# A change to a kernel

A Trainium2 kernel in raw Bass. Each change is traced through the code before it is run; then its result is given, and at the end why.

## The inputs

From the reference program:

~~~python
kernel_name = 'mk_metaformer_d1_conv_nchw256_r2_66d7ad'
_drawn_inputs = setup_inputs
def setup_inputs(seed: int=0):
    np.random.seed(seed)
    _w = jnp.asarray
    def _rec_inputs():
        import jax
        import jax.numpy as jnp
        _gk = jax.random.key(seed)
        x = -0.000125 + 0.9999 * jax.random.normal(jax.random.fold_in(_gk, 1), (32, 128, 32, 32), jnp.float32)
        return x
    x = _rec_inputs()
    def _L0_conv_setup():
        import jax, jax.numpy as jnp
        from jax import lax
        import numpy as np
        K = 3
        PAD = 1
        STRIDE = 1
        key = jax.random.key(seed)
        ks = jax.random.split(key, 6)
        b, c, h, w = (32, 128, 32, 32)
        dim = 128
        x = jax.random.normal(ks[0], (b, c, h, w), dtype=jnp.float32)
        w1 = jax.random.normal(ks[1], (dim * K * K, dim), dtype=jnp.float32) * 0.02
        b1 = jax.random.normal(ks[2], (dim * K * K,), dtype=jnp.float32) * 0.02
        w2 = jax.random.normal(ks[3], (dim * K * K, dim), dtype=jnp.float32) * 0.02
        b2 = jax.random.normal(ks[4], (dim * K * K,), dtype=jnp.float32) * 0.02
        bias = jnp.zeros((dim,), dtype=jnp.float32)
        return {'x': x, 'w1': w1, 'b1': b1, 'w2': w2, 'b2': b2, 'bias': bias}
    _L0_conv_all = _L0_conv_setup()
    _L0_conv_in = {k: v for k, v in _L0_conv_all.items() if k in ('w1', 'b1', 'w2', 'b2', 'bias')}
    del _L0_conv_all
    def _L0_ffn_setup():
        import jax, jax.numpy as jnp
        import numpy as np
        TOP_K = 2
        key = jax.random.key(seed)
        ks = jax.random.split(key, 4)
        B, L, D, H, E = (8, 2048, 128, 512, 8)
        s = 0.02
        return {'x': jax.random.normal(ks[0], (B, L, D), jnp.float32), 'Wg': jax.random.normal(ks[1], (D, E), jnp.float32) * s, 'bg': jnp.zeros((E,), jnp.float32), 'W1': jax.random.normal(ks[2], (E, D, H), jnp.float32) * s, 'b1': jnp.zeros((E, H), jnp.float32), 'W2': jax.random.normal(ks[3], (E, H, D), jnp.float32) * s, 'b2': jnp.zeros((E, D), jnp.float32)}
    _L0_ffn_all = _L0_ffn_setup()
    _L0_ffn_in = {k: v for k, v in _L0_ffn_all.items() if k in ('Wg', 'bg', 'W1', 'b1', 'W2', 'b2')}
    del _L0_ffn_all
    return {'x': x, 'L0_conv_w1': _L0_conv_in['w1'], 'L0_conv_b1': _L0_conv_in['b1'], 'L0_conv_w2': _L0_conv_in['w2'], 'L0_conv_b2': _L0_conv_in['b2'], 'L0_conv_bias': _L0_conv_in['bias'], 'L0_ffn_Wg': _L0_ffn_in['Wg'], 'L0_ffn_bg': _L0_ffn_in['bg'], 'L0_ffn_W1': _L0_ffn_in['W1'], 'L0_ffn_b1': _L0_ffn_in['b1'], 'L0_ffn_W2': _L0_ffn_in['W2'], 'L0_ffn_b2': _L0_ffn_in['b2']}
def setup_inputs(seed=0):
    import zlib
    import numpy as np
    out = dict(_drawn_inputs(seed))
    spreads = {'L0_conv_bias': (0.0, 0.33),
     'L0_ffn_bg': (0.0, 0.741),
     'L0_ffn_b1': (0.0, 0.8),
     'L0_ffn_b2': (0.0, 0.467)}
    factors = {'L0_ffn_Wg': 3.31, 'L0_ffn_W1': 6.1, 'L0_ffn_W2': 5.562}
    for name, (base, spread) in spreads.items():
        noise = np.random.default_rng([zlib.crc32(name.encode()), seed]).standard_normal(out[name].shape)
        drawn = base * np.exp(spread * noise) if base else spread * noise
        out[name] = jnp.asarray(drawn.astype(out[name].dtype))
    for name, factor in factors.items():
        out[name] = (out[name] * factor).astype(out[name].dtype)
    return out
~~~

## The kernel

This version passes the check below. Parts that the changes do not touch are left out, as marked.

~~~python
from contextlib import ExitStack
import concourse.bass as bass
from concourse import mybir
ALU = mybir.AluOpType
ACT = mybir.ActivationFunctionType
AX_X = mybir.AxisListType.X
F32 = mybir.dt.float32
F16 = mybir.dt.float16
BF16 = mybir.dt.bfloat16
I32 = mybir.dt.int32
U32 = mybir.dt.uint32
P = 128
# ... lines 13 to 19 left out
class Chain:
    def __init__(self, eng, sem, per_round):
        self.eng, self.sem, self.per_round, self.base, self.n = eng, sem, per_round, 0, 0
    def begin(self, n):
        self.base, self.n = n * self.per_round, 0
    def begin_at(self, base):
        self.base, self.n = base, 0
    def mark(self, ins):
        self.n += 1
        ins.then_inc(self.sem, 1)
    def wait(self):
        self.eng.wait_ge(self.sem, self.base + self.n)
    def link(self, ins):
        self.mark(ins)
        self.wait()
    def end(self):
        assert self.n == self.per_round, (self.n, self.per_round)
def conv_moe_block(nc, x, conv_w1, conv_b1, conv_w2, conv_b2, conv_bias, Wg, bg, W1, b1, W2, b2, out):
    NIMG, C, HH, WW = x.shape
    PIX = HH * WW
    NBLK = PIX // P
    NTOK = NIMG * PIX
    E, D, H = W1.shape
# ... lines 43 to 46 left out
    NU, NB2 = NIMG // 2, 2 * NBLK
# ... lines 48 to 53 left out
    DVE_TAPS = [k for k in range(TAPS) if k not in PE_TAPS]
    taps_pe = (PE_TAPS + (MORE,), PE_TAPS)
    taps_dve = ([k for k in DVE_TAPS if k != MORE], DVE_TAPS)
    NPAIR = E * (E - 1) // 2
# ... lines 58 to 61 left out
    NREG = max(NUP, NPAIR - NUP)
    T = 2 * P
    TB = T // P
    CAP = NTOK + 2 * T
    OFF = [a * (2 * E - a - 1) // 2 for a in range(E - 1)]
    NT = (NTOK + NPAIR * (T - 1)) // T
    NT_COLS = -(-NT // P)
    KS = 32
    QF = (NIMG // 2) * KS
# ... lines 71 to 74 left out
    assert NT + QF < JUMP
    assert 4 * NBLK == KS and KS >= NPAIR and PIX == 4 * QTR
    RW = D + 5
    W_LO, W_HI, ID, NMR, RSTD = range(D, D + 5)
    O_1H, O_1L, O_2, O_B2 = 0, H, 2 * H, 4 * H
    EW = 4 * H + D
    RING = 12
# ... lines 82 to 87 stand in the diff
    x_v = x.rearrange("n c h w -> n c (h w)")
    out_v = out.rearrange("n c h w -> n c (h w)")
    row = lambda v, n: v.rearrange("(a n) -> a n", a=1)
    with ExitStack() as ctx:
        def sb(name, shape, dt=F32, held=ctx):
            return held.enter_context(nc.sbuf_tensor(name, shape, dt))
        def psum(name, cols):
            return ctx.enter_context(nc.psum_tensor(name, [P, cols], F32))
        def sem(name):
            return ctx.enter_context(nc.semaphore(name))
# ... lines 98 to 100 left out
        ident = sb("ident", [P, P])
# ... lines 102 to 107 left out
        pair_base = sb("pair_base", [P, NPAIR])
        tile_no = sb("tile_no", [P, NT_COLS])
        pad_rows = sb("pad_rows", [P, TB, RW])
# ... lines 111 to 130 left out
        psA = psum("psA", 1024)
# ... lines 132 to 135 left out
        R_CNT, R_TAP = NB2 * NPAIR, (NB2 + 1) * NPAIR
        assert R_TAP + 4 * TAPS <= 512 and NB2 * G <= 512
        psVar, psConv = psV[:, 0:HALF], psV[:, HALF:2 * HALF]
        s_load = sem("weights_loaded")
        s_stage = sem("stage_loaded")
        s_const = sem("constants_made")
        s_ones, s_centre = sem("ones_made"), sem("centre_w_made")
        s_high2 = sem("w2_high")
        s_b2, s_b1 = sem("b2_loaded"), sem("b1_negated")
        s_high, s_low = sem("weights_high"), sem("weights_low")
        s_shift = sem("w1_centred")
        s_setup_pe = sem("setup_products")
        s_setup_act, s_setup_low = sem("setup_act"), sem("setup_low")
        pool16_ready = sem("pool16_ready")
        s_setup_dve = sem("setup_dve")
        x_in = [sem(f"x_in{j}") for j in range(4)]
        xc_ready, sq_ready, var_ready, ln_ready, sd_ready = map(sem, ("xc_ready", "sq_ready", "var_ready", "ln_ready", "sd_ready"))
        l_ready, sum_ready = sem("l_ready"), sem("sum_ready")
        tap_ready, z_ready, ez_ready, taps_ready, diag_ready, conv_ready = map(
            sem, ("tap_ready", "z_ready", "ez_ready", "taps_ready", "diag_ready", "conv_ready"))
        cv_ready, x_used, x1_ready = map(sem, ("cv_ready", "x_used", "x1_ready"))
        tok_ready, stat_ready, ssq_ready, tln_ready, rstd_ready, kept = map(
            sem, ("tok_ready", "stat_ready", "ssq_ready", "tln_ready", "rstd_ready", "kept"))
        lg_ready, gap_ready, e2_ready, pairs_ready, rank_ready, idx_ready = map(
            sem, ("lg_ready", "gap_ready", "e2_ready", "pairs_ready", "rank_ready", "idx_ready"))
        rank_read, routed_ready = sem("rank_read"), sem("routed_ready")
        rows_out = [sem(f"rows_out{j}") for j in range(5)]
        ch_tap, ch_win, ch4, chb = map(sem, ("dve_tap_logits", "dve_window", "dve_s4", "dve_b"))
        tab_ready, tab_turned, tab_in, padded, need_ready = map(sem, ("tab_ready", "tab_turned", "tab_in", "padded", "need_ready"))
        row_in = [sem(f"row_in{r}") for r in range(RING)]
        y_out = [sem(f"y_out{r}") for r in range(RING)]
        xn_done, row_seen = sem("xn_done"), sem("row_seen")
        xT_ready, xh_done, xl_done, h_ready, g_done, hi_dve, hi_act, lo_done, y_ready, ya_done, yt_done = map(
            sem, ("xT_ready", "xh_done", "xl_done", "h_ready", "g_done", "hi_dve", "hi_act", "lo_done", "y_ready",
                  "ya_done", "yt_done"))
        ye_in = [sem(f"ye_in{j}") for j in range(4)]
        yT_ready, o_ready = sem("yT_ready"), sem("o_ready")
        o_out = [sem(f"o_out{j}") for j in range(4)]
        yq_in = [sem(f"yq_in{c}") for c in range(4)]
        oq_out = [sem(f"oq_out{c}") for c in range(4)]
        oq_done = sem("oq_done")
# ... lines 177 to 183 left out
        rstd, nmr = ([sb(f"{n}{p}", [P, NB2]) for p in range(2)] for n in ("rstd", "nmr"))
        lg, lg2, eq, sc, m1h, m2h, mh = (sb(n, [P, NB2, E]) for n in ("lg", "lg2", "eq", "sc", "m1h", "m2h", "mh"))
        m1, m2, s1, s2, gap, den, wa, flag, idf = (sb(n, [P, NB2]) for n in ("m1", "m2", "s1", "s2", "gap", "den", "wa", "flag", "idf"))
        gaps, e2 = (sb(n, [P, NB2, 2]) for n in ("gaps", "e2"))
        pairs = sb("pairs", [P, NB2, NPAIR], BF16)
        by2, by4, by8, by16 = (sb(f"pairs_by{n}", [P, NB2 // n, NPAIR], BF16) for n in (2, 4, 8, 16))
        pos = sb("pos", [P, NB2, NPAIR])
        hist = sb("hist", [P, (NU + 1) * NPAIR])
        idx = [sb(f"idx{p}", [P, NB2], I32) for p in range(3)]
        zero28 = sb("zero28", [P, NPAIR])
        cw_flat = cw[:, :, :].rearrange("p a k -> p (a k)")
        up_to, new, tend, jump = (cw_flat[:, a:a + n] for a, n in ((0, QF + KS), (QF + KS, QF), (2 * QF + KS, QF), (3 * QF + KS, QF)))
        base_i = sb("base_i", [P, NPAIR], I32)
        tp, tst, trow, ta, tb_, tt1, down_, tq, over = (sb(n, [P, NT_COLS]) for n in ("tp", "tst", "trow", "ta", "tb", "tt1", "grows_down", "queue_at", "over"))
        tq_i = sb("tq_i", [P, NT_COLS], I32)
        past = sb("past", [P, NT_COLS, E - 2])
        off_k, off_step = sb("off_k", [P, E - 2]), sb("off_step", [P, E - 2])
        tab = sb("tab", [1, NT_COLS * P], I32)
        need = sb("need", [1, 2], I32)
        tab_off = sb("tab_off", [1, NT_COLS * P * 2], I32)
        phase_a = ExitStack()
        xb = [sb(f"xb{j}", [P, PIX], held=phase_a) for j in range(4)]
        sq = sb("sq", [P, PIX], held=phase_a)
        lnv = sb("lnv", [P, PIX], held=phase_a)
        sd = sb("sd", [P, PIX], held=phase_a)
        seen, spare = lnv[:, 0:NU * NPAIR], lnv[:, QF:QF + NU * NPAIR].bitcast(I32)
        sel = lnv[:, QF:2 * QF]
        lp = [sb(f"lp{j}", [P, PH, PW], held=phase_a) for j in range(4)]
        x1 = [sb(f"x1_{j}", [P, PIX], held=phase_a) for j in range(4)]
        diag = [sb(f"diag{k}", [P, len(taps_pe[k]), P], held=phase_a) for k in range(2)]
        cv = [sb(f"cv{k}", [P, PIX], held=phase_a) for k in range(2)]
        rows = [sb(f"rows{p}", [P, NB2, RW], held=phase_a) for p in range(3)]
        turn_w = sb("turn_w", [P, P + G], held=phase_a)
# ... lines 217 to 222 stand in the diff
        xh = [sb(f"xh{q}", [P, T], F16) for q in range(4)]
        xl = [sb(f"xl{q}", [P, T], F16) for q in range(4)]
        g = [sb(f"g{side}", [P, HS * T]) for side in range(2)]
        gh = [[sb(f"gh{side}{q}", [P, HS * T], F16) for q in range(2)] for side in range(2)]
        gl = [[sb(f"gl{side}{q}", [P, HS * T], F16) for q in range(2)] for side in range(2)]
        ya = [sb(f"ya{q}", [P, TB, 2 * D]) for q in range(4)]
        yt = [sb(f"yt{r}", [P, TB, D]) for r in range(RING)]
        yq = [sb(f"yq{c}", [P, 2, D]) for c in range(4)]
        oq = [sb(f"oq{c}", [P, QTR]) for c in range(4)]
        ye = [sb(f"ye{j}", [P, NBLK, D]) for j in range(4)]
# ... lines 233 to 236 left out
        spread = lambda t: t[:, :].unsqueeze(2).broadcast_to([P, NB2, E])
        per_blk = lambda t, n: t[:, :].unsqueeze(1).broadcast_to([P, NB2, n])
        FIRST, LAST = 6, NU - 2
        class Step:
# ... lines 241 to 243 left out
            def on(self, stage):
                return not self.fixed or 0 <= 2 * self.t + self.r - (stage - 1) < NU
# ... lines 246 to 257 left out
        LAST_STEPS = [Step(s // 2, s % 2) for s in range(NU, NU + 3)]
# ... lines 259 to 275 left out
        def pad(eng, k):
# ... lines 277 to 283 left out
            eng.dma_start(rows_dram[bass.ds(first, T), :].rearrange("(p b) f -> p b f", b=TB), pad_rows[:, :, :]).then_inc(padded, 16)
        block = ctx.enter_context(nc.Block())
        @block.sync
        def _(sp):
            for free in oq_out:
                sp.sem_inc(free, 16)
            sp.sem_inc(oq_done, 2)
            def load(n, q):
                sp.dma_start(xb[q][:, :], x_v[n] if isinstance(n, int) else x_v[bass.ds(n, 1)].rearrange("a c m -> (a c) m")).then_inc(x_in[q], 16)
# ... lines 293 to 301 left out
            ):
                sp.dma_start(dst, src).then_inc(s_load, 16)
            for j in range(1, 4):
                load(j, j)
            sp.dma_start(stage_2, W2.rearrange("e (s p) d -> p e s d", p=P)).then_inc(s_stage, 16)
            sp.wait_ge(s_const, 1)
            b2_flat = b2.rearrange("(a e) d -> a (e d)", a=1)
            sp.dma_start(b2st[0:1, :], b2_flat).then_inc(s_b2, 16)
            sp.dma_start(b2st[32:33, :], b2_flat).then_inc(s_b2, 16)
            sp.wait_ge(s_low, 1)
            sp.dma_start(stage_1, W1.rearrange("e d h -> d e h")).then_inc(s_stage, 16)
            with sp.Fori(0, NIMG // 4 - 1, 1) as t:
                for j in range(4):
                    sp.wait_ge(x_used, 4 * t + j + 1)
                    load(4 * t + j + 4, j)
            sp.wait_ge(tab_ready, 1)
            for k in range(NPAIR // 2 + 1):
                pad(sp, k)
            sp.wait_ge(tab_in, 1)
            for j, turns in enumerate((NU // 2, NU // 2, NU // 2 - 1, NU // 2 - 1)):
                sp.wait_ge(rows_out[j], 16 * NBLK * turns)
            sp.wait_ge(need_ready, 1)
            need_rows = sp.value_load(need[0:1, 0:1], min_val=16, max_val=16 * NB2)
            need_pads = sp.value_load(need[0:1, 1:2], min_val=16, max_val=16 * (NPAIR + 1))
            def load_rows(first, r):
                sp.dma_start(rt[r][:, :, :], rows_dram[bass.ds(first, T), :].rearrange("(p b) f -> p b f", b=TB)).then_inc(row_in[r], 16)
            def load_quarter(c, n):
                sp.dma_start(yq[c][:, :, :], y_img[bass.ds(n, 1), :, 2 * c:2 * c + 2, :].rearrange("a p b d -> (a p) b d")).then_inc(yq_in[c], 16)
            def store_quarter(c, n):
                sp.dma_start(out_v[bass.ds(n, 1), :, c * QTR:(c + 1) * QTR].rearrange("a c m -> (a c) m"), oq[c][:, :]).then_inc(oq_out[c], 16)
            def load_image(n):
                j = n % 4
                sp.dma_start(ye[j][:, :, :], y_img[n]).then_inc(ye_in[j], 16)
            def turnover(j, r, t):
                if not isinstance(j, int) or j < NT:
                    first = sp.value_load(tab[0:1, j:j + 1] if isinstance(j, int) else tab[0:1, bass.ds(j, 1)], min_val=0, max_val=NREG * CAP)
                sp.wait_ge(y_out[r], 16 * TB * t)
# ... lines 339 to 342 left out
                if not isinstance(j, int) or 0 <= j - lag < NQ:
                    sp.wait_ge(oq_done, j - lag + 3)
                    store_quarter(c, n)
                c, n = (r - Q_SP) % 4, 3 * t + (r - Q_SP) // 4
                if not isinstance(j, int) or 0 <= j - Q_SP < NQ:
                    if not isinstance(j, int) or j - Q_SP >= 4:
                        sp.wait_ge(xT_ready, j - Q_SP + Q_PE)
                    load_quarter(c, n)
            for r in range(RING):
                first = sp.value_load(tab[0:1, r:r + 1], min_val=0, max_val=NREG * CAP)
# ... lines 353 to 361 stand in the diff
                    sp.wait_ge(y_out[r], 16 * TB * t)
                    load_rows(first, r)
            for j in range(Q_SP, Q_SP + RING):
                turnover(j, j % RING, j // RING)
            with sp.Fori(Q_SP // RING + 1, ROUNDS, 1) as t:
                for r in range(RING):
                    turnover(RING * t + r, r, t)
            for j in range(RING * ROUNDS, NT + RING):
                turnover(j, j % RING, j // RING)
                if j - RING == NT - 1 - NB2 // TB:
# ... lines 372 to 375 left out
            for j in range(4):
                sp.wait_ge(o_out[j], 16)
                sp.wait_ge(oq_out[j], 16 + 16 * (NQ // 4))
        @block.gpsimd
        def _(pool):
            gp = nc.gpsimd
            gp.memset(ones[:, :], 1.0)
            gp.memset(mean_w[:, :], 1.0 / C)
            gp.memset(eps_c[:, :], LN_C_EPS).then_inc(s_ones, 1)
            pool.wait_ge(s_ones, 1)
            gp.affine_select(out=ident[:, :], in_=ones[:, :], compare_op=ALU.is_equal, fill=0.0, base=0,
                             pattern=[[-1, P]], channel_multiplier=1).then_inc(s_ones, 1)
            gp.memset(b2st[:, :], 0.0).then_inc(s_const, 1)
            for j in range(4):
                gp.memset(lp[j][:, :, :], 0.0)
            gp.memset(ones_b[:, :], 1.0)
# ... lines 392 to 397 stand in the diff
            for p, pair in enumerate((0, 1, NU - 1)):
                gp.iota(rows[p][:, :, ID].rearrange("p (k b) -> p k b", k=2).bitcast(I32), [[PIX, 2], [1, NBLK]], base=(2 * pair - 4) * PIX,
                        channel_multiplier=NBLK)
            gp.memset(pad_rows[:, :, :], 0.0)
            gp.iota(desc[:, :], [[-1, E]], base=E, channel_multiplier=0, allow_small_or_imprecise_dtypes=True)
            gp.iota(tile_no[:, :], [[P, NT_COLS]], base=0, channel_multiplier=1, allow_small_or_imprecise_dtypes=True)
            gp.iota(pair_base[:, :], [[1, NPAIR]], base=0, channel_multiplier=0,
                    allow_small_or_imprecise_dtypes=True).then_inc(s_const, 1)
            pool.wait_ge(s_const, 2)
            gp.iota(pad_rows[:, :, ID].bitcast(I32), [[0, TB]], base=NTOK, channel_multiplier=1)
            gp.affine_select(out=tri[:, :], in_=ones[:, :], compare_op=ALU.is_gt, fill=0.0, base=0,
                             pattern=[[1, P]], channel_multiplier=-1).then_inc(s_const, 1)
# ... lines 410 to 414 left out
            def scatter(p):
# ... lines 416 to 420 left out
                for b in range(NB2):
                    gp.indirect_dma_start(rows_dram, bass.IndirectOffsetOnAxis(ap=idx[p][:, b:b + 1].bitcast(U32), axis=0),
                                          rows[p][:, b, :], None).then_inc(rows_out[2 * p + b // NBLK if p < 2 else 4], 16)
            with pool.Fori(0, NU // 2 - 1, 1) as t:
# ... lines 425 to 428 left out
            def normalise(j, r, t):
                q = r % 4
                pool.wait_ge(row_in[r % RING], 16 * (t + r // RING + 1))
                if not isinstance(j, int) or j >= 4:
                    pool.wait_ge(xT_ready, j - 3)
                pool.sem_inc(row_seen, 1)
                for b in range(TB):
                    last = gp.tensor_scalar(xn[q][:, b, :], rt[r % RING][:, b, 0:D], rt[r % RING][:, b, RSTD:RSTD + 1],
                                            rt[r % RING][:, b, NMR:NMR + 1], ALU.mult, ALU.add)
                last.then_inc(xn_done, 1)
            def finish(j, r):
                pool.wait_ge(ya_done, 2 * j + 2)
                gp.tensor_tensor(yt[r][:, :, :], ya[r % 4][:, :, 0:D], ya[r % 4][:, :, D:2 * D], ALU.add).then_inc(yt_done, 1)
                pool.reg_alu(tiles, tiles, 1, ALU.add)
                pool.wait_ge(s_const, 3)
                pool.wait_ge(yt_done, tiles)
                for b in range(TB):
                    gp.indirect_dma_start(y_dram, bass.IndirectOffsetOnAxis(ap=rt[r][:, b, ID:ID + 1].bitcast(U32), axis=0),
                                          yt[r][:, b, :], None, bounds_check=NTOK - 1, oob_is_err=False).then_inc(y_out[r], 16)
            for j in range(AHEAD):
                normalise(j, j, 0)
            for j in range(RING):
                normalise(j + AHEAD, j + AHEAD, 0)
                finish(j, j)
            with pool.Fori(1, ROUNDS - 1, 1) as t:
                for r in range(RING):
                    normalise(RING * t + r + AHEAD, r + AHEAD, t)
                    finish(RING * t + r, r)
            for j in range(RING * (ROUNDS - 1), NT):
                if j + AHEAD < NT:
                    normalise(j + AHEAD, (j + AHEAD) % RING, (j + AHEAD) // RING)
                finish(j, j % RING)
        @block.scalar
        def _(act):
            sc_ = nc.scalar
            act.wait_ge(s_ones, 1)
            sc_.add_instruction(mybir.InstLoadActFuncSet(name=nc.get_next_instruction_name(), act_func_set_id=EXP_LN_TABLES, ins=[], outs=[]))
            def high_taps(n):
                act.wait_ge(s_setup_pe, n + 1)
                sc_.activation(cwT[:, n // 3, 3 * (n % 3):3 * (n % 3) + 3, 0, :], psT[:, (n % 2) * HALF:(n % 2) * HALF + 3 * P].rearrange("p (k c) -> p k c", c=P),
                               ACT.Copy, scale=(2 * (n // 3) - 1) * WSCALE).then_inc(s_setup_act, 1)
            def gate_bias():
                act.wait_ge(s_setup_pe, 7)
                sc_.activation(bgb[:, :], psG[:, 64:64 + E], ACT.Copy).then_inc(s_setup_act, 1)
            def high_w2(first, end):
                if first == 0:
                    act.wait_ge(s_stage, 16)
                for e in range(first, end):
                    sc_.activation(w2_e[:, e, :, 0, :], stage_2[:, e, :, :], ACT.Copy, scale=WSCALE).then_inc(s_high2, 1)
            def high_b2():
                act.wait_ge(s_b2, 32)
                sc_.activation(b2_e, b2st[:, :].rearrange("p (e d) -> p e d", e=E), ACT.Copy, scale=WSCALE).then_inc(s_high, 2)
            def square(st_, k):
# ... lines 482 to 484 left out
                sc_.activation(sq[:, :], psA[:, :], ACT.Square).then_inc(sq_ready, 1)
            def inv_std(st_, k, h):
# ... lines 487 to 489 left out
                sc_.activation(lnv[:, cols], psVar, ACT.Ln, bias=eps_c[:, :]).then_inc(ln_ready, 1)
# ... lines 491 to 493 left out
                sc_.activation(sd[:, cols], lnv[:, cols], ACT.Exp, scale=-0.5).then_inc(sd_ready, 1)
            def sum_up(st_, k):
                act.wait_ge(l_ready, st_.count(1, 2, k + 1))
                sc_.activation(img(sq), inner(2 * st_.slot(1) + k), ACT.Copy, scale=1.0 / PIX, accum_out=pooled[st_.slot(1)][:, 0, k:k + 1]).then_inc(sum_ready, 1)
# ... lines 498 to 506 left out
            def take(st_, k, h):
# ... lines 508 to 510 left out
                sc_.activation(cv[k][:, h * HALF:(h + 1) * HALF], psConv, ACT.Identity, bias=conv_b[:, :], scale=1.0).then_inc(cv_ready, 1)
            def token_std(st_, k):
# ... lines 513 to 526 left out
                sc_.activation(tln[:, :], ssq[:, :], ACT.Ln, bias=eps_t[:, :], scale=1.0 / D).then_inc(tln_ready, 1)
                act.wait_ge(tln_ready, n)
                sc_.activation(rstd[st_.slot(3)][:, k * NBLK:(k + 1) * NBLK], tln[:, :], ACT.Exp, scale=-0.5).then_inc(rstd_ready, 1)
            def keep(st_, k):
                p = st_.row_slot(3)
                if not st_.fixed or (st_.turns(3) > 0 and not st_.last(3)):
                    act.wait_ge(rows_out[2 * p + k], 16 * NBLK * st_.turns(3))
# ... lines 534 to 538 left out
                sc_.activation(rows[p][:, blks, RSTD], rstd[st_.slot(3)][:, blks], ACT.Copy, scale=2.0).then_inc(kept, 1)
            def weights_of(st_):
                act.wait_ge(gap_ready, st_.count(4, 1, 1))
                sc_.activation(e2[:, :, :], gaps[:, :, :], ACT.Exp).then_inc(e2_ready, 1)
            def high_w1(first, end):
                for e in range(first, end):
                    act.wait_ge(s_shift, e + 1)
                    sc_.activation(wall_e[:, e, O_1H:O_1L], shift_bank[e], ACT.Copy, scale=WSCALE).then_inc(s_high, 1)
            def step(st_):
# ... lines 548 to 553 left out
                for k in range(2):
# ... lines 555 to 582 left out
                    if k == 1 and st_.on(1):
                        act.wait_ge(z_ready, st_.count(1, 1, 1))
                        sc_.activation(ez[:, :, :], zd[:, :, :], ACT.Exp).then_inc(ez_ready, 1)
# ... lines 586 to 597 left out
            s16, s17, s18 = LAST_STEPS
# ... lines 599 to 609 left out
            weights_of(s17)
            token_std(s17, 0)
            keep(s17, 0)
            high_w1(0, 4)
            token_std(s17, 1)
            keep(s17, 1)
            high_w1(4, 5)
            weights_of(s18)
            act.wait_ge(tab_ready, 1)
            for k in range(NPAIR // 2 + 1, NPAIR + 1):
                pad(act, k)
            high_w1(5, E)
            def high(j, r):
                act.wait_ge(xT_ready, j + 1)
                if not isinstance(j, int) or j >= 4:
                    act.wait_ge(h_ready, 4 * j - 12)
                sc_.activation(xh[r % 4][:, :], psA[:, 512 * (r % 2):512 * (r % 2) + T], ACT.Copy).then_inc(xh_done, 1)
            def out_quarter(j, r):
                c, m = r % 4, j - Q_PE
                act.wait_ge(xT_ready, j + 4)
                act.wait_ge(oq_out[c], 4 * j - 4 * c - 4 * Q_PE + 16)
                sc_.activation(oq[c][:, :], psA[:, 512 * ((r + 3) % 2) + T:512 * ((r + 3) % 2) + T + QTR], ACT.Copy).then_inc(oq_done, 1)
            def gelu(j, side, r):
                q = r % 2
                for n in range(2):
# ... lines 635 to 638 left out
                    sc_.activation(g[side][:, cols], hbank[side][:, cols], ACT.Gelu, scale=1.0 / WSCALE).then_inc(g_done, 1)
                for n in range(1 - side, 2):
# ... lines 641 to 644 left out
                    sc_.activation(gh[side][q][:, cols], g[side][:, cols], ACT.Copy).then_inc(hi_act, 1)
# ... lines 646 to 675 left out
        def _(pe):
            te = nc.tensor
# ... lines 678 to 686 left out
            def gate_products():
                te.matmul(psG[:, 64:64 + E], ones[0:1, :], bgrow[:, :], start=True, stop=True)
                te.matmul(psG[:, 128:128 + E], mean_w[:, :], wg[:, :], start=True, stop=True).then_inc(s_setup_pe, 1)
# ... lines 690 to 699 left out
            def variance(st_, k, h):
# ... lines 701 to 704 left out
                te.matmul(psVar, mean_w[:, :], sq[:, h * HALF:(h + 1) * HALF], start=True, stop=True).then_inc(var_ready, 1)
# ... lines 706 to 808 left out
            def centre_w1(first, end):
                for e in range(first, end):
                    te.matmul(shift_bank[e], centre_w[:, :], stage_1[:, e, :], start=True, stop=False)
                    te.matmul(shift_bank[e], ident[0:E, e:e + 1].broadcast_to([E, P]), b1n[:, :], start=False, stop=True).then_inc(s_shift, 1)
            run_steps(pe, step)
            s16, s17, s18 = LAST_STEPS
# ... lines 815 to 824 left out
            turn(s17, 0)
            ranks(s17)
# ... lines 827 to 831 left out
            turn(s17, 1)
            pe.wait_ge(kept, NIMG)
            centre_w1(4, 5)
            ranks(s18)
            centre_w1(5, 7)
            pe.wait_ge(rank_read, NU)
            centre_w1(7, E)
            pe.wait_ge(tab_ready, 2)
            pe.wait_ge(s_low, 4)
            n = NT_COLS * P
# ... lines 842 to 849 stand in the diff
                at = 2 * j
                pe.load(off[r % 4] + off[r % 4 + 1], tab_off[0:1, at:at + 4] if isinstance(j, int) else tab_off[0:1, bass.ds(at, 4)])
            def weights(r, side):
                return pe.snap(off[r % 4][side], min_val=0, max_val=(E - 1) * EW)
            def turn_rows(j, r):
                pe.wait_ge(xn_done, j + 1)
                if not isinstance(j, int) or j >= 2:
                    pe.wait_ge(xl_done, j - 1)
                    pe.wait_ge(xh_done, j - 1)
                for b in range(TB):
                    last = te.transpose(psA[:, 512 * (r % 2) + b * P:512 * (r % 2) + (b + 1) * P], xn[r % 4][:, b, :], ident[:, :])
                return last
            def turn_quarter(j, r):
                c, at = r % 4, 512 * ((r + 3) % 2) + T
# ... lines 864 to 867 left out
                for b in range(2):
                    last = te.transpose(psA[:, at + b * P:at + (b + 1) * P], yq[c][:, b, :], ident[:, :])
# ... lines 870 to 884 left out
            def down(j, side, r):
# ... lines 886 to 902 left out
                bias = wall[:, bass.ds(w + O_B2, D)]
# ... lines 904 to 948 left out
        def _(dve):
            v = nc.vector
            dve.wait_ge(s_ones, 2)
            v.tensor_tensor(centre_w[:, :], ident[:, :], mean_w[:, :], ALU.subtract).then_inc(s_centre, 1)
            def low_taps(n):
# ... lines 954 to 956 left out
                v.scalar_tensor_tensor(out=part[:, :, 1, :], in0=psT[:, (n % 2) * HALF:(n % 2) * HALF + 3 * P].rearrange("p (k c) -> p k c", c=P),
                                       scalar=(2 * (n // 3) - 1) * WSCALE, in1=part[:, :, 0, :], op0=ALU.mult, op1=ALU.subtract).then_inc(s_setup_low, 1)
            def setup():
# ... lines 960 to 964 left out
                v.tensor_scalar(pair_base[:, NUP:NPAIR], pair_base[:, NUP:NPAIR], float(CAP), float(CAP * (1 - NUP) - 1), ALU.mult, ALU.add).then_inc(s_setup_dve, 1)
                dve.wait_ge(s_setup_dve, 1)
                v.tensor_copy(hist[:, 0:NPAIR], pair_base[:, :])
            def gate_weights():
                dve.wait_ge(s_setup_act, 7)
                v.tensor_tensor(cbd[:, :], cb[:, 1, :], cb[:, 0, :], ALU.subtract)
                v.tensor_scalar(b1n[:, :], b1r[:, :], 1.0 / D, None, ALU.mult).then_inc(s_b1, 1)
# ... lines 972 to 980 left out
            def low_b2():
                dve.wait_ge(s_high, 2)
                v.scalar_tensor_tensor(out=b2low[:, :].rearrange("p (e d) -> p e d", e=E), in0=b2st[:, :].rearrange("p (e d) -> p e d", e=E), scalar=WSCALE, in1=b2_e, op0=ALU.mult, op1=ALU.subtract).then_inc(s_setup_dve, 1)
# ... lines 984 to 989 left out
            def norm(st_, k):
# ... lines 991 to 994 left out
                v.tensor_tensor_reduce(inner(j), img(psA), img(sd), 1.0, LEAST, ALU.mult, ALU.max, pooled[st_.slot(1)][:, 1, k:k + 1]).then_inc(l_ready, 1)
# ... lines 996 to 1022 left out
            def window(st_, stage, k, first, end):
                j, n = 2 * st_.slot(stage) + k, st_.count(stage, 2, k)
                if first == 0:
                    c_win.begin_at(st_.count(stage, len(taps_dve[0]) + len(taps_dve[1]) - 2, k * (len(taps_dve[0]) - 1)))
                    dve.wait_ge(x_used, n + 1)
                for m in range(first, end):
                    dy, dx = divmod(taps_dve[k][m], 3)
                    ins = v.scalar_tensor_tensor(out=img(x1[j]), in0=lp[j][:, dy:dy + HH, dx:dx + WW],
                                                 scalar=taps[st_.slot(stage)][:, taps_dve[k][m], k:k + 1],
                                                 in1=img(x1[j]), op0=ALU.mult, op1=ALU.add)
                    if m < len(taps_dve[k]) - 1:
                        c_win.link(ins)
                    else:
                        ins.then_inc(x1_ready, 1)
            def shifts(st_):
# ... lines 1038 to 1040 left out
                v.scalar_tensor_tensor(out=lg[:, :, :], in0=neg[p][:, :, 0:E], scalar=-1.0, in1=spread(rstd[p]), op0=ALU.mult, op1=ALU.mult).then_inc(lg_ready, 1)
# ... lines 1042 to 1074 left out
            def place(st_):
# ... lines 1076 to 1081 left out
                v.tensor_tensor(after, now, psR[:, R_CNT:R_CNT + NPAIR], ALU.add).then_inc(rank_read, 1)
            def own_places(st_):
                c4.mark(v.tensor_tensor(pos[:, :, :], pos[:, :, :], pairs[:, :, :], ALU.mult))
            def number(st_):
# ... lines 1086 to 1089 left out
                if not st_.fixed or (st_.turns(4) > 0 and not st_.last(4)):
                    for k in range(2):
                        dve.wait_ge(rows_out[2 * st_.slot(4) + k], 16 * NBLK * st_.turns(4))
                v.scalar_tensor_tensor(out=idx[st_.row_slot(4)][:, :], in0=idf[:, :], scalar=-1.0, in1=idf[:, :], op0=ALU.mult, op1=ALU.max).then_inc(idx_ready, 1)
            def weigh(st_):
# ... lines 1095 to 1102 left out
                v.tensor_scalar(r_[:, :, ID].bitcast(I32), r_[:, :, ID].bitcast(I32), 4 * PIX, None, ALU.add).then_inc(routed_ready, 1)
                c4.end()
            N_DVE = len(DVE_TAPS)
            def step(st_):
# ... lines 1107 to 1138 left out
                if st_.on(2):
                    window(st_, 2, 0, 3, N_DVE - 1)
# ... lines 1141 to 1149 left out
            def low_w1(first, end):
                for e in range(first, end):
                    dve.wait_ge(s_high, 2 + e + 1)
                    v.scalar_tensor_tensor(out=wall_e[:, e, O_1L:O_2], in0=shift_bank[e], scalar=WSCALE, in1=wall_e[:, e, O_1H:O_1L], op0=ALU.mult, op1=ALU.subtract).then_inc(s_low, 1)
            cb_ = Chain(dve, chb, 0)
            def tiles_up_to(first, end):
                link = cb_.link
                n = (end - first) * NPAIR
                some, some_i = seen[:, 0:n], spare[:, 0:n]
                if first == 0:
                    link(v.memset(up_to, 0.0))
                link(v.tensor_tensor(some.rearrange("p (s k) -> p s k", k=NPAIR), hist[:, (first + 1) * NPAIR:(end + 1) * NPAIR].rearrange("p (s k) -> p s k", k=NPAIR),
                                     pair_base[:, :].unsqueeze(1).broadcast_to([P, end - first, NPAIR]), ALU.subtract))
                link(v.scalar_tensor_tensor(out=some, in0=some, scalar=-1.0, in1=some, op0=ALU.mult, op1=ALU.max))
                link(v.tensor_scalar(some, some, float(T - 1), None, ALU.add))
# ... lines 1165 to 1180 stand in the diff
            second_choice(s16)
            window(s16, 3, 1, 0, N_DVE)
            place(s16)
            own_places(s16)
            number(s16)
            weigh(s16)
            add_image(s16, 0)
            window(s16, 2, 0, 0, N_DVE - 1)
            shifts(s16)
            first_choice(s17)
            second_choice(s17)
            add_image(s16, 1)
            window(s17, 3, 1, 0, 1)
            place(s17)
            own_places(s17)
            number(s17)
# ... lines 1197 to 1203 stand in the diff
            second_choice(s18)
            place(s18)
            own_places(s18)
            number(s18)
            weigh(s18)
            link = cb_.link
            dve.wait_ge(idx_ready, NU)
            v.tensor_copy(base_i[:, :], hist[:, NU * NPAIR:(NU + 1) * NPAIR]).then_inc(tab_ready, 1)
            tiles_up_to(NU - 1, NU)
            link(v.tensor_tensor(new, up_to[:, KS:KS + QF], up_to[:, 0:QF], ALU.subtract))
            link(v.scalar_tensor_tensor(out=jump, in0=up_to[:, 1:1 + QF], scalar=float(JUMP), in1=up_to[:, KS:KS + QF], op0=ALU.add, op1=ALU.subtract))
            link(v.tensor_tensor_scan(tend, new, zero28[:, 0:1].broadcast_to([P, QF]), 0.0, ALU.add, ALU.add))
            for c in range(NT_COLS):
                link(v.scalar_tensor_tensor(out=sel, in0=tend, scalar=tile_no[:, c:c + 1], in1=jump, op0=ALU.is_le, op1=ALU.mult))
                link(v.tensor_reduce(tst[:, c:c + 1], sel, AX_X, ALU.add))
            link(v.tensor_scalar(tq[:, :], tst[:, :], float(JUMP // 2), None, ALU.add))
            link(v.tensor_copy(tq_i[:, :], tq[:, :]))
            link(v.tensor_scalar(tq_i[:, :], tq_i[:, :], JUMP.bit_length() - 1, None, ALU.arith_shift_right))
            link(v.tensor_copy(tq[:, :], tq_i[:, :]))
            link(v.tensor_scalar(tq_i[:, :], tq_i[:, :], KS - 1, None, ALU.bitwise_and))
            link(v.scalar_tensor_tensor(out=tst[:, :], in0=tq[:, :], scalar=float(-JUMP), in1=tst[:, :], op0=ALU.mult, op1=ALU.add))
            link(v.tensor_copy(tp[:, :], tq_i[:, :]))
            link(v.tensor_scalar(over[:, :], tq[:, :], float(QF), float(NREG * CAP // T), ALU.is_ge, ALU.mult))
# ... lines 1227 to 1232 stand in the diff
            link(v.scalar_tensor_tensor(out=trow[:, :], in0=down_[:, :], scalar=float((CAP - T - NUP * CAP) // T), in1=trow[:, :], op0=ALU.mult, op1=ALU.add))
            link(v.tensor_tensor(trow[:, :], trow[:, :], over[:, :], ALU.max))
            link(v.tensor_scalar(trow[:, :], trow[:, :], float(NREG * CAP // T), None, ALU.min))
            starts = lambda t: t[:, :].unsqueeze(1).broadcast_to([P, NT_COLS, E - 2])
            link(v.tensor_tensor(past[:, :, :], tp[:, :].unsqueeze(2).broadcast_to([P, NT_COLS, E - 2]), starts(off_k), ALU.is_ge))
            link(v.tensor_reduce(ta[:, :], past[:, :, :], AX_X, ALU.add))
            link(v.tensor_tensor(past[:, :, :], past[:, :, :], starts(off_step), ALU.mult))
            link(v.tensor_reduce(tb_[:, :], past[:, :, :], AX_X, ALU.add))
            link(v.tensor_tensor(tb_[:, :], tb_[:, :], tp[:, :], ALU.add))
            v.tensor_scalar(tb_[:, :], tb_[:, :], 1.0, float(E - 1), ALU.add, ALU.min).then_inc(tab_ready, 1)
            low_w1(4, 5)
            dve.wait_ge(tab_turned, 1)
            n = NT_COLS * P
            v.tensor_scalar(tab[:, :], psA[0:1, 0:n], float(T), None, ALU.mult)
# ... lines 1247 to 1252 stand in the diff
                v.tensor_tensor(xl[r % 4][:, :], psA[:, 512 * (r % 2):512 * (r % 2) + T], xh[r % 4][:, :], ALU.subtract).then_inc(xl_done, 1)
            def split(j, side, r):
                q = r % 2
                if not isinstance(j, int) or j >= 2:
                    dve.wait_ge(y_ready, 2 * j + side - 3)
                for n in range(2):
                    cols = slice(n * HT, (n + 1) * HT)
# ... lines 1260 to 1266 left out
            def combine(j, side, r):
# ... lines 1268 to 1273 left out
                for b in range(TB):
                    bank = ybank[side][:, 2 * b * D:2 * (b + 1) * D]
# ... lines 1276 to 1328 left out
~~~

## The check

Each version is built for the chip and then run in the instruction-level simulator with its race detector on. The run must end, and the outputs must be finite and agree with the reference within bounds. A version can fail by a data race, a semaphore race, a deadlock, NaN or inf, wrong values, a read of memory that it has not written, or a refusal by the build. The simulator fills memory that was never written with NaN and refuses most reads of bytes that still belong to an earlier tile. The race detector takes semaphore waits and drains, with what follows from them, as order. Queue order serves between TensorE's matmuls and transposes, except in the row-tile case below; on another engine it does not order a compute instruction's write after an earlier compute instruction's read, whatever the distance. It also counts as data races, when nothing orders them, two engines on one PSUM bank and 32-partition quadrant, reads included; two matmuls from different row tiles of one tiling mode into one bank and quadrant; and two Pool instructions in which different Q7 cores both read or both write the same 16 partitions, the cores being counted from each operand's start partition. A wait on an engine's compute instruction covers its earlier compute instructions. Most reads of SBUF or PSUM bytes last written under another tensor's name are refused, padding included.

## Change 1, to the kernel above

~~~diff
--- before.py
+++ after.py
@@ -82,6 +82,7 @@
     ROUNDS = NT // RING
     BODY = 4
     AHEAD = 5
+    EARLY = 4
     assert RING % BODY == 0 and BODY % 4 == 0 and ROUNDS > 2
     rows_dram = nc.dram_tensor("rows_by_pair", [NREG * CAP + T, RW], F32).ap()
     y_dram = nc.dram_tensor("token_out", [NTOK, D], F32).ap()
@@ -217,6 +218,7 @@
         wgc = turn_w[:, P:P + G]
         neg = [sb(f"neg{p}", [P, NB2, G], held=phase_a) for p in range(2)]
         fit, fits = sb("fit", [P, NPAIR], held=phase_a), sb("fits", [P, 1], held=phase_a)
+        list_no = sb("list_no", [P, NPAIR], held=phase_a)
         phase_a.close()
         rt = [sb(f"rt{r}", [P, TB, RW]) for r in range(RING)]
         xn = [sb(f"xn{q}", [P, TB, D]) for q in range(4)]
@@ -353,9 +355,10 @@
                 if r == 0:
                     sp.wait_ge(rows_out[4], need_rows)
                     sp.wait_ge(padded, need_pads)
+                if r == EARLY:
+                    sp.wait_ge(rows_out[4], 16 * NB2)
+                    sp.wait_ge(padded, 16 * (NPAIR + 1))
                 load_rows(first, r)
-            sp.wait_ge(rows_out[4], 16 * NB2)
-            sp.wait_ge(padded, 16 * (NPAIR + 1))
             with sp.Fori(1, Q_SP // RING, 1) as t:
                 for r in range(RING):
                     first = sp.value_load(tab[0:1, bass.ds(RING * t + r, 1)], min_val=0, max_val=NREG * CAP)
@@ -392,6 +395,7 @@
             gp.memset(eps_t[:, :], LN_T_EPS)
             gp.memset(bias_sel[:, :], 0.0)
             gp.memset(zero28[:, :], 0.0)
+            gp.iota(list_no[:, :], [[1, NPAIR]], base=0, channel_multiplier=0, allow_small_or_imprecise_dtypes=True)
             for s in range(1, E - 1):
                 gp.memset(off_k[:, s - 1:s], float(OFF[s]))
                 gp.memset(off_step[:, s - 1:s], float(1 - OFF[s] + OFF[s - 1]))
@@ -842,8 +846,10 @@
             for at, col in ((psA[0:1, 0:n], trow), (psA[0:1, HALF:HALF + n], ta), (psA[0:1, HALF + n:HALF + 2 * n], tb_)):
                 for c in range(NT_COLS):
                     last = te.matmul(at[:, c * P:(c + 1) * P], col[:, c:c + 1], ident[:, :], start=True, stop=True)
+            last = te.matmul(psA[0:1, n:n + P], fits[:, :], ident[:, :], start=True, stop=True)
             last.then_inc(tab_turned, 1)
             pe.wait_ge(tab_in, 1)
+            pe.wait_ge(need_ready, 1)
             pe.wait_ge(s_low, 2 + E)
             off = [[pe.alloc_register(f"off{q}{side}") for side in range(2)] for q in range(4)]
             def experts(j, r):
@@ -1165,16 +1171,19 @@
                 link(v.tensor_copy(some_i, some))
                 link(v.tensor_scalar(some_i, some_i, T.bit_length() - 1, None, ALU.arith_shift_right))
                 link(v.tensor_copy(up_to[:, KS * (first + 1):KS * (end + 1)].rearrange("p (s k) -> p s k", k=KS)[:, :, 0:NPAIR], some_i.rearrange("p (s k) -> p s k", k=NPAIR)))
-            def first_tiles():
+            def whole_tiles():
                 link = cb_.link
-                begun, whole = seen[:, 0:NPAIR], seen[:, (NU - 2) * NPAIR:(NU - 1) * NPAIR]
-                link(v.tensor_scalar(fit[:, :], whole, float(2 * T - 1), None, ALU.is_ge))
-                link(v.scalar_tensor_tensor(out=fit[:, :], in0=begun, scalar=float(T), in1=fit[:, :], op0=ALU.is_ge, op1=ALU.mult))
-                link(v.scalar_tensor_tensor(out=fit[:, :], in0=begun, scalar=float(2 * T - 1), in1=fit[:, :], op0=ALU.is_le, op1=ALU.mult))
+                whole = seen[:, (NU - 2) * NPAIR:(NU - 1) * NPAIR]
+                link(v.scalar_tensor_tensor(out=fit[:, :], in0=list_no[:, :], scalar=tp[:, 0:1], in1=whole, op0=ALU.is_equal, op1=ALU.mult))
                 link(v.tensor_reduce(fits[:, :], fit[:, :], AX_X, ALU.add))
-                link(v.tensor_scalar(fits[:, :], fits[:, :], float(NPAIR), None, ALU.is_ge))
-                v.tensor_scalar(need[:, 0:1], fits[0:1, :], float(16 - 16 * NB2), float(16 * NB2), ALU.mult, ALU.add)
-                v.tensor_scalar(need[:, 1:2], fits[0:1, :], float(-16 * NPAIR), float(16 * (NPAIR + 1)), ALU.mult, ALU.add).then_inc(need_ready, 1)
+                link(v.tensor_scalar(fit[:, 0:1], tt1[:, 0:1], float(T), float(2 * T - 1), ALU.mult, ALU.add))
+                link(v.tensor_tensor(fits[:, :], fits[:, :], fit[:, 0:1], ALU.is_ge))
+            def needs():
+                link = cb_.link
+                link(v.tensor_reduce(fit[0:1, 0:1], psA[0:1, NT_COLS * P:NT_COLS * P + EARLY], AX_X, ALU.add))
+                link(v.tensor_scalar(fit[0:1, 1:2], fit[0:1, 0:1], float(EARLY), None, ALU.is_ge))
+                v.tensor_scalar(need[:, 0:1], fit[0:1, 1:2], float(16 - 16 * NB2), float(16 * NB2), ALU.mult, ALU.add)
+                v.tensor_scalar(need[:, 1:2], fit[0:1, 1:2], float(-16 * NPAIR), float(16 * (NPAIR + 1)), ALU.mult, ALU.add).then_inc(need_ready, 1)
             run_steps(dve, step)
             s16, s17, s18 = LAST_STEPS
             first_choice(s16)
@@ -1197,7 +1206,6 @@
             weigh(s17)
             window(s17, 3, 1, 1, N_DVE)
             tiles_up_to(0, NU - 1)
-            first_tiles()
             low_w1(0, 4)
             shifts(s17)
             first_choice(s18)
@@ -1227,6 +1235,7 @@
             link(v.tensor_scalar(trow[:, :], tp[:, :], float(CAP // T), None, ALU.mult))
             link(v.tensor_tensor(tt1[:, :], tile_no[:, :], tst[:, :], ALU.add))
             link(v.tensor_tensor(trow[:, :], trow[:, :], tt1[:, :], ALU.add))
+            whole_tiles()
             link(v.tensor_scalar(down_[:, :], tp[:, :], float(NUP), None, ALU.is_ge))
             link(v.tensor_tensor(tt1[:, :], tt1[:, :], down_[:, :], ALU.mult))
             link(v.scalar_tensor_tensor(out=trow[:, :], in0=tt1[:, :], scalar=-2.0, in1=trow[:, :], op0=ALU.mult, op1=ALU.add))
@@ -1247,6 +1256,7 @@
             for side in range(2):
                 last = v.tensor_scalar(tab_off[:, :].rearrange("a (n s) -> a n s", s=2)[:, :, side], psA[0:1, HALF + side * n:HALF + (side + 1) * n], float(EW), None, ALU.mult)
             last.then_inc(tab_in, 1)
+            needs()
             low_w1(5, E)
             def low(j, r):
                 dve.wait_ge(xh_done, j + 1)
~~~

### Trace

1. Hunks in order.
 - `EARLY = 4` is a new constant.
 - `list_no` is a new [P, 28] F32 tensor at the end of phase A.
 - SP: the waits on `rows_out[4]` at 16*NB2 and on `padded` at 16*(NPAIR+1) move from after the 12 first loads to r == 4.
 - Pool: an iota into `list_no`.
 - PE: one more matmul, `fits` into `psA[0:1, n:n+P]`, now carrying `tab_turned`, and a new wait on `need_ready`.
 - DVE: `first_tiles` becomes `whole_tiles` (writes `fit`, `fits`; reads `list_no`, `tp`, `tt1`, `seen`) and `needs` (reads psA; writes `fit`, `need`; increments `need_ready`). The first call goes away and two new calls appear.

2. Numbers. NTOK = 32768, E = 8, NPAIR = 28, T = 256, TB = 2. NT = (32768 + 7140)//256 = 155, so NT_COLS = 2 and n = 256. NU = 16, NB2 = 16, QF = 512, KS = 32.

3. Is `list_no` written before DVE reads it? The Pool iota precedes `pair_base`'s iota with `.then_inc(s_const, 1)`. DVE rewrites `pair_base` in `setup`; its wait is in left-out lines. A wait covering `pair_base` covers this earlier Pool instruction, and long chains through Pool's scatters separate them too. The destination starts at partition 0, so core k writes its own 16 partitions. `list_no` adds 112 bytes per partition to phase A; no total can be formed.

4. Does `whole` survive until its later read? It is `seen[:, 14*28:15*28]`, that is lnv columns 392:420. `tiles_up_to(0, 15)` leaves |hist − base| + 255 after 15 pairs there. The later `tiles_up_to(NU - 1, NU)` writes `seen[:, 0:28]` and spare columns 512:540. `sel` is columns 512:1024. `up_to`, `new`, `tend` and `jump` live in `cw`. None reaches 392:420, so the value survives, still under the name lnv.

5. The arithmetic for one tile. Partition p of column 0 is tile p. `fit` keeps `whole` where `list_no == tp`, and the reduce gives count + 255. At the call `tt1 = tile_no + tst`, the tile's index in its list; the product with `down_` comes afterwards. The threshold is tt1*256 + 511. For index 0: count ≥ 256; for index 2: count ≥ 768. So 1 means the tile was filled by pairs 0 to 14. Every op is linked, so the reuse of `fit[:, 0:1]` and the in-place `fits` are ordered. All partitions give 0 or 1, and the identity product meets no NaN.

6. The PE product. `fits` is finished before the second `tab_ready` increment, which follows later on DVE, and PE holds `pe.wait_ge(tab_ready, 2)`. The output is columns 256:384, in psA bank 0 beside the table columns 0:256. Does its start flag harm those? By the Trainium skill's PSUM page, `first_mm` clears bits over the bank but not data, and those groups are closed. The increment sits on the last matmul, and matmuls complete in program order, so DVE's wait covers all of them.

7. `needs` reads `psA[0:1, 256:260]`, tiles 0 to 3, sums them and compares with 4. One PSUM input and outputs on SBUF partition 0 are legal. Can PE write bank 0 meanwhile? `turn_rows` writes psA, and the added `pe.wait_ge(need_ready, 1)` stands before it. ACT's `high_w1(5, E)` reads `shift_bank[5]` upward in the same window; DVE's `tab` read of bank 0 is in that window as well, so the window adds no new bank, though the assignments are in left-out lines. `need` gets 16 or 256, and 16 or 464, within the load limits. Both writes precede or carry `need_ready`.

8. Deadlock? SP waits for `tab_in`, then `rows_out`, then `need_ready`. DVE reaches `needs` right after `tab_in`, needing only its own chain. PE's new wait depends on DVE alone. Pool's scatters and the pads depend on neither. The order is acyclic.

9. SP, slow case: need is 256 and 464, so r == 0 waits for everything and r == 4 repeats it. Fast case: r = 0..3 load after 16 and 16; r = 4..11 and the later loop have the full waits. Do the first four loads read rows being written? `rows_out[0..3]` are waited for at 8, 8, 7, 7 turns, which is pairs 0 to 14 complete. A tile marked whole lies entirely below the count after those pairs; the last scatter writes at or past that count. Pads start at the final count. For downward lists, `trow` takes (CAP − T) minus tt1 tiles, mirroring the positions. The addresses are disjoint. The y_dram traffic likewise loads quarters beside scatters to other rows.

10. Do those loads overwrite sources of the last scatter? `rt[r]` is 2*133*4 = 1064 bytes, so `rt[0..3]` take about the first 4,300 bytes of phase A: `xb[0]` and a little of `xb[1]`. `rows[2]` lies after xb, sq, lnv, sd, lp and x1, more than 60 KB further. `fit`, `fits` and `list_no` lie beyond that again. `idx[2]` is outside phase A. No overlap.

11. Is the partial wait a semaphore race? In the fast case, `rows_out[4] >= 16` can be met while 16 scatters share that semaphore, and `padded >= 16` while SP and ACT both increment it. The Trainium skill's DMA page warns that an intermediate value does not say which data landed. The loads depend on none of those DMAs, since step 9 makes their bytes disjoint, so no data rests on which increment came. Still, different increments can meet that wait. The form of the wait and both values are old; the condition selecting them is new and easier to satisfy, since one list outside 1..256 after the first pair no longer forces the slow path. Which path the older version took depends on the data, so this is left open.

12. Weighing. No missing order, uninitialised read, overlap or arithmetic slip was found. The riskiest new access is the load of tiles 0 to 3 beside the last scatter, closed by the threshold `tt1*T + 2T - 1` together with the full waits on `rows_out[0..3]`. The residual risk is the partial waits of step 11 being reported as a semaphore race. The forecast is a pass.

Verdict before the run: it passes the check (chance of passing: 70 in 100).

### Result

The version failed with a semaphore race.

~~~text
SemaphoreRace: SP (I-371) waits for semaphore $154 rows_out4 >= 16, which can be met by Pool (I-1913) (incremented it to 16) and also by Pool (I-1958) (incremented it to 256): on hardware the wait may pass after either.
~~~

## Trying a fix

Step 11 found it: `need_rows` is 16, and I-1913 (to 16) and I-1958 (to 256) are unordered scatters on `rows_out4`. Each count needs one fixed first increment, with the others issued after it. `padded` has the same slip across SP and ACT.

~~~diff
--- before.py
+++ after.py
@@ -320,4 +320,6 @@
             for k in range(NPAIR // 2 + 1):
                 pad(sp, k)
+                if k == 0:
+                    sp.wait_ge(padded, 16)
             sp.wait_ge(tab_in, 1)
             for j, turns in enumerate((NU // 2, NU // 2, NU // 2 - 1, NU // 2 - 1)):
@@ -426,4 +428,6 @@
                     gp.indirect_dma_start(rows_dram, bass.IndirectOffsetOnAxis(ap=idx[p][:, b:b + 1].bitcast(U32), axis=0),
                                           rows[p][:, b, :], None).then_inc(rows_out[2 * p + b // NBLK if p < 2 else 4], 16)
+                    if p == 2 and b == 0:
+                        pool.wait_ge(rows_out[4], 16)
             with pool.Fori(0, NU // 2 - 1, 1) as t:
                 for p in range(2):
@@ -621,4 +625,5 @@
             weights_of(s18)
             act.wait_ge(tab_ready, 1)
+            act.wait_ge(padded, 16)
             for k in range(NPAIR // 2 + 1, NPAIR + 1):
                 pad(act, k)
~~~

Every later scatter and pad is issued after a wait on the first one's full 16, so each partial wait counts one fixed increment. Totals stay 256 and 464. SP's first pad needs nothing from ACT after `tab_ready`, so no cycle appears. What remains is that the early loads now run beside the last scatters and pads, where a data race could have been hidden; the disjoint rows make a pass likelier. Chance of passing: 77 in 100.

The patched version passed the check.

The run confirms, for its inputs, that the race is gone and that the early loads bring no other; it was not run on a chip. The patch cures it, giving up overlap: 15 scatters wait for the first to land, and the other 28 pads for SP's first, whichever path is taken. The `padded` hunks were not tested alone, and "needs nothing from ACT" guesses at the left-out body of `pad`.

## Why change 1 failed

The deciding rule is the check's: on a semaphore that only DMAs raise, an increment that a wait does not count is safe only if ordered after the wait or after the increments that it counted. Before the change, `first_tiles` wanted all 28 lists at 1 to 256 rows after the first pair, so the full count was likely chosen. On a chip the data would likely be unharmed, since the early loads read only finished rows.

The trace in hindsight. Step 11 found the right wait and then dropped it: "The form of the wait and both values are old", "so this is left open". It let disjoint data (step 9) weigh against a check on semaphores alone, although it also wrote that "different increments can meet that wait". The check lists a semaphore race as a failure apart from a data race.

What remained was whether the fast path would be taken. `first_tiles` asked all 28 lists to hold 1 to 256 rows after 2048 tokens and 256 or more after pair 14. The new test asks only that four tiles be filled by 15 pairs, 30720 tokens, or about 1097 per list on average. That should have moved the forecast to a semaphore race. Step 12 repeated the mistake by ranking it as a residual risk, and its "No missing order" was wrong: the increments that the wait did not count lacked one. The similar `padded` wait was the second suspect; the patched version keeps both partial values and orders the later increments after the first.

To carry over. When a change loosens the condition that selects a runtime wait value, test each selectable value against every increment of that semaphore: a value below the final count of several DMAs in flight together is a reported race even where the data are disjoint, unless the increments it does not count are ordered after the wait or after those it counts.
